# Clean-up of trivially met waits and leftover code: routed gather loop on GpSimd, PSUM ring fills on TensorE, edge-column views on VectorE

A Trainium2 kernel in raw Bass, reviewed for correctness before it was run.

## The reference

~~~python
import numpy as np
import jax
import jax.numpy as jnp
def _softmax(x, axis=-1):
    return jax.nn.softmax(x, axis=axis)
def _gelu(x):
    return jax.nn.gelu(x, approximate=True)
def _silu(x):
    return jax.nn.silu(x)
def _sigmoid(x):
    return jax.nn.sigmoid(x)
def _layernorm(x, axis=-1, eps=1e-05):
    m = jnp.mean(x, axis=axis, keepdims=True)
    v = jnp.var(x, axis=axis, keepdims=True)
    return (x - m) / jnp.sqrt(v + eps)
def _scatter_add(tgt, idx, src, axis=0):
    return tgt.at[idx].add(src)
def _segment_sum(src, seg, n):
    return jax.ops.segment_sum(src, seg, n)
kernel_name = 'mk_seq_preln_d1_jaxref_r4_7b0c52'
def setup_inputs(seed: int=0):
    np.random.seed(seed)
    _w = jnp.asarray
    def _L0_attn_setup():
        import jax, jax.numpy as jnp
        import numpy as np
        HID = 256
        NH = 4
        HD = HID // NH
        KS = 4
        C = 64
        EPS = 1e-05
        B = 4
        L = 1024
        def _causal_dwconv(x, w):
            xc = jnp.moveaxis(x, 1, 2)
            y = jax.lax.conv_general_dilated(xc, w, window_strides=(1,), padding=[(w.shape[-1] - 1, 0)], dimension_numbers=('NCH', 'OIH', 'NCH'), feature_group_count=w.shape[0])
            return jnp.moveaxis(jax.nn.silu(y), 1, 2)
        def _forward(x, Wq, Wk, Wv, Wb, conv_q, conv_k, conv_v, g, Wo):
            Bx, Lx, _ = x.shape
            N = Lx // C
            q = _causal_dwconv(x @ Wq, conv_q).reshape(Bx, Lx, NH, HD)
            k = _causal_dwconv(x @ Wk, conv_k).reshape(Bx, Lx, NH, HD)
            v = _causal_dwconv(x @ Wv, conv_v).reshape(Bx, Lx, NH, HD)
            q = q / jnp.linalg.norm(q, axis=-1, keepdims=True)
            k = k / jnp.linalg.norm(k, axis=-1, keepdims=True)
            beta = jax.nn.sigmoid(x @ Wb)
            Q = q.reshape(Bx, N, C, NH, HD)
            K = k.reshape(Bx, N, C, NH, HD)
            V = v.reshape(Bx, N, C, NH, HD)
            bta = beta.reshape(Bx, N, C, NH, 1)
            Kb = K * bta
            Vb = V * bta
            A = jnp.einsum('bnihd,bnjhd->bnij', Kb, K)
            T0 = jnp.eye(C, dtype=x.dtype) - jnp.tril(A, -1)
            col = jnp.arange(C)
            def body(i, T):
                row = jax.lax.dynamic_slice_in_dim(T, i, 1, axis=2)[:, :, 0]
                acc = jnp.einsum('bnj,bnjc->bnc', row, T)
                new_row = jnp.where(col < i, row + acc, row)
                return jax.lax.dynamic_update_slice_in_dim(T, new_row[:, :, None, :], i, axis=2)
            T = jax.lax.fori_loop(1, C, body, T0)
            W = jnp.einsum('bnij,bnjhd->bnihd', T, Kb)
            U = jnp.einsum('bnij,bnjhd->bnihd', T, Vb)
            def chunk_step(S, inp):
                q_i, k_i, w_i, u0 = inp
                Sd = jnp.diagonal(S, axis1=-2, axis2=-1)
                u_i = u0 - w_i * Sd[:, None]
                o_inter = q_i * Sd[:, None]
                A_i = jnp.tril(jnp.einsum('bchd,bchd->bc', q_i, k_i))
                o_intra = A_i[:, :, None, None] * u_i
                S = S + jnp.einsum('bchd,bche->bhde', k_i, u_i)
                return (S, o_inter + o_intra)
            xs = tuple((jnp.moveaxis(a, 1, 0) for a in (Q, K, W, U)))
            S0 = jnp.zeros((Bx, NH, HD, HD), x.dtype)
            S, O = jax.lax.scan(chunk_step, S0, xs)
            o = jnp.moveaxis(O, 0, 1).reshape(Bx, Lx, NH, HD)
            o = o * jax.lax.rsqrt(jnp.mean(o * o, axis=-1, keepdims=True) + EPS) * g
            out = o.reshape(Bx, Lx, NH * HD) @ Wo
            return (out, S)
        def _reference_tuple_inner(x, Wq, Wk, Wv, Wb, conv_q, conv_k, conv_v, g, Wo):
            return _forward(x, Wq, Wk, Wv, Wb, conv_q, conv_k, conv_v, g, Wo)
        key = jax.random.key(seed)
        ks = jax.random.split(key, 9)
        return {'x': jax.random.normal(ks[0], (B, L, HID), jnp.float32), 'Wq': jax.random.normal(ks[1], (HID, HID), jnp.float32) * 0.02, 'Wk': jax.random.normal(ks[2], (HID, HID), jnp.float32) * 0.02, 'Wv': jax.random.normal(ks[3], (HID, HID), jnp.float32) * 0.02, 'Wb': jax.random.normal(ks[4], (HID, NH), jnp.float32) * 0.02, 'conv_q': jax.random.normal(ks[5], (HID, 1, KS), jnp.float32) * 0.5, 'conv_k': jax.random.normal(ks[6], (HID, 1, KS), jnp.float32) * 0.5, 'conv_v': jax.random.normal(ks[7], (HID, 1, KS), jnp.float32) * 0.5, 'g': jnp.ones((HD,), jnp.float32), 'Wo': jax.random.normal(ks[8], (HID, HID), jnp.float32) * 0.02}
    _L0_attn_in = _L0_attn_setup()
    def _L0_ffn_setup():
        import jax, jax.numpy as jnp
        import numpy as np
        D = 256
        F = 4 * D
        E = 8
        NS = 2
        TOP_K = 2
        B, S = (2, 256)
        key = jax.random.key(seed)
        ks = jax.random.split(key, 7)
        w = 1.0 / np.sqrt(D)
        wf = 1.0 / np.sqrt(F)
        return {'x': jax.random.normal(ks[0], (B, S, D), jnp.float32), 'centroids': jax.random.normal(ks[1], (E, D), jnp.float32) * w, 'routing_bias': jnp.zeros((E,), jnp.float32), 'Wfc_r': jax.random.normal(ks[2], (E, F, D), jnp.float32) * w, 'Wproj_r': jax.random.normal(ks[3], (E, D, F), jnp.float32) * wf, 'Wfc_sh': jax.random.normal(ks[4], (NS, F, D), jnp.float32) * w, 'Wproj_sh': jax.random.normal(ks[5], (NS, D, F), jnp.float32) * wf}
    _L0_ffn_in = _L0_ffn_setup()
    _d = {'L0_attn_x': _L0_attn_in['x'], 'L0_attn_Wq': _L0_attn_in['Wq'], 'L0_attn_Wk': _L0_attn_in['Wk'], 'L0_attn_Wv': _L0_attn_in['Wv'], 'L0_attn_Wb': _L0_attn_in['Wb'], 'L0_attn_conv_q': _L0_attn_in['conv_q'], 'L0_attn_conv_k': _L0_attn_in['conv_k'], 'L0_attn_conv_v': _L0_attn_in['conv_v'], 'L0_attn_g': _L0_attn_in['g'], 'L0_attn_Wo': _L0_attn_in['Wo'], 'L0_ffn_centroids': _L0_ffn_in['centroids'], 'L0_ffn_routing_bias': _L0_ffn_in['routing_bias'], 'L0_ffn_Wfc_r': _L0_ffn_in['Wfc_r'], 'L0_ffn_Wproj_r': _L0_ffn_in['Wproj_r'], 'L0_ffn_Wfc_sh': _L0_ffn_in['Wfc_sh'], 'L0_ffn_Wproj_sh': _L0_ffn_in['Wproj_sh']}
    _x0 = _d['L0_attn_x']
    _d['L0_attn_x'] = jax.random.normal(jax.random.fold_in(jax.random.key(seed), 1), (2, 2048, 256), dtype=_x0.dtype)
    del _x0
    return _d
def reference(L0_attn_x, L0_attn_Wq, L0_attn_Wk, L0_attn_Wv, L0_attn_Wb, L0_attn_conv_q, L0_attn_conv_k, L0_attn_conv_v, L0_attn_g, L0_attn_Wo, L0_ffn_centroids, L0_ffn_routing_bias, L0_ffn_Wfc_r, L0_ffn_Wproj_r, L0_ffn_Wfc_sh, L0_ffn_Wproj_sh):
    def _L0_attn_ref(x, Wq, Wk, Wv, Wb, conv_q, conv_k, conv_v, g, Wo):
        import jax, jax.numpy as jnp
        import numpy as np
        HID = 256
        NH = 4
        HD = HID // NH
        KS = 4
        C = 64
        EPS = 1e-05
        B = 4
        L = 1024
        def _causal_dwconv(x, w):
            xc = jnp.moveaxis(x, 1, 2)
            y = jax.lax.conv_general_dilated(xc, w, window_strides=(1,), padding=[(w.shape[-1] - 1, 0)], dimension_numbers=('NCH', 'OIH', 'NCH'), feature_group_count=w.shape[0])
            return jnp.moveaxis(jax.nn.silu(y), 1, 2)
        def _forward(x, Wq, Wk, Wv, Wb, conv_q, conv_k, conv_v, g, Wo):
            Bx, Lx, _ = x.shape
            N = Lx // C
            q = _causal_dwconv(x @ Wq, conv_q).reshape(Bx, Lx, NH, HD)
            k = _causal_dwconv(x @ Wk, conv_k).reshape(Bx, Lx, NH, HD)
            v = _causal_dwconv(x @ Wv, conv_v).reshape(Bx, Lx, NH, HD)
            q = q / jnp.linalg.norm(q, axis=-1, keepdims=True)
            k = k / jnp.linalg.norm(k, axis=-1, keepdims=True)
            beta = jax.nn.sigmoid(x @ Wb)
            Q = q.reshape(Bx, N, C, NH, HD)
            K = k.reshape(Bx, N, C, NH, HD)
            V = v.reshape(Bx, N, C, NH, HD)
            bta = beta.reshape(Bx, N, C, NH, 1)
            Kb = K * bta
            Vb = V * bta
            A = jnp.einsum('bnihd,bnjhd->bnij', Kb, K)
            T0 = jnp.eye(C, dtype=x.dtype) - jnp.tril(A, -1)
            col = jnp.arange(C)
            def body(i, T):
                row = jax.lax.dynamic_slice_in_dim(T, i, 1, axis=2)[:, :, 0]
                acc = jnp.einsum('bnj,bnjc->bnc', row, T)
                new_row = jnp.where(col < i, row + acc, row)
                return jax.lax.dynamic_update_slice_in_dim(T, new_row[:, :, None, :], i, axis=2)
            T = jax.lax.fori_loop(1, C, body, T0)
            W = jnp.einsum('bnij,bnjhd->bnihd', T, Kb)
            U = jnp.einsum('bnij,bnjhd->bnihd', T, Vb)
            def chunk_step(S, inp):
                q_i, k_i, w_i, u0 = inp
                Sd = jnp.diagonal(S, axis1=-2, axis2=-1)
                u_i = u0 - w_i * Sd[:, None]
                o_inter = q_i * Sd[:, None]
                A_i = jnp.tril(jnp.einsum('bchd,bchd->bc', q_i, k_i))
                o_intra = A_i[:, :, None, None] * u_i
                S = S + jnp.einsum('bchd,bche->bhde', k_i, u_i)
                return (S, o_inter + o_intra)
            xs = tuple((jnp.moveaxis(a, 1, 0) for a in (Q, K, W, U)))
            S0 = jnp.zeros((Bx, NH, HD, HD), x.dtype)
            S, O = jax.lax.scan(chunk_step, S0, xs)
            o = jnp.moveaxis(O, 0, 1).reshape(Bx, Lx, NH, HD)
            o = o * jax.lax.rsqrt(jnp.mean(o * o, axis=-1, keepdims=True) + EPS) * g
            out = o.reshape(Bx, Lx, NH * HD) @ Wo
            return (out, S)
        def _reference_tuple_inner(x, Wq, Wk, Wv, Wb, conv_q, conv_k, conv_v, g, Wo):
            return _forward(x, Wq, Wk, Wv, Wb, conv_q, conv_k, conv_v, g, Wo)
        return _reference_tuple_inner(x, Wq, Wk, Wv, Wb, conv_q, conv_k, conv_v, g, Wo)[0]
    def _L0_ffn_ref(x, centroids, routing_bias, Wfc_r, Wproj_r, Wfc_sh, Wproj_sh):
        import jax, jax.numpy as jnp
        import numpy as np
        D = 256
        F = 4 * D
        E = 8
        NS = 2
        TOP_K = 2
        B, S = (2, 256)
        raw = jnp.einsum('bsd,ed->bse', x, centroids)
        routing_scores = jax.nn.sigmoid(raw)
        balanced = jax.nn.sigmoid(raw + routing_bias)
        _, top_idx = jax.lax.top_k(balanced, TOP_K)
        gathered = jnp.take_along_axis(routing_scores, top_idx, axis=-1)
        top_w = jax.nn.softmax(gathered, axis=-1)
        combine = jnp.sum(jax.nn.one_hot(top_idx, E, dtype=x.dtype) * top_w[..., None], axis=-2)
        h_sh = jax.nn.gelu(jnp.einsum('bsd,nfd->bsnf', x, Wfc_sh), approximate=False)
        shared_out = jnp.einsum('bsnf,ndf->bsd', h_sh, Wproj_sh)
        h_r = jax.nn.gelu(jnp.einsum('bsd,efd->bsef', x, Wfc_r), approximate=False)
        expert_out = jnp.einsum('bsef,edf->bsed', h_r, Wproj_r)
        routed_out = jnp.einsum('bsed,bse->bsd', expert_out, combine)
        return x + shared_out + routed_out
    x = L0_attn_x
    x = x + _L0_attn_ref(_layernorm(x, axis=-1), L0_attn_Wq, L0_attn_Wk, L0_attn_Wv, L0_attn_Wb, L0_attn_conv_q, L0_attn_conv_k, L0_attn_conv_v, L0_attn_g, L0_attn_Wo)
    x = x + _L0_ffn_ref(_layernorm(x, axis=-1), L0_ffn_centroids, L0_ffn_routing_bias, L0_ffn_Wfc_r, L0_ffn_Wproj_r, L0_ffn_Wfc_sh, L0_ffn_Wproj_sh)
    return x
_drawn_inputs = setup_inputs
def setup_inputs(seed=0):
    import zlib
    import numpy as np
    out = dict(_drawn_inputs(seed))
    spreads = {'L0_attn_g': (1.0, 0.2), 'L0_ffn_routing_bias': (0.0, 0.1)}
    factors = {}
    for name, (base, spread) in spreads.items():
        noise = np.random.default_rng([zlib.crc32(name.encode()), seed]).standard_normal(out[name].shape)
        drawn = base * np.exp(spread * noise) if base else spread * noise
        out[name] = jnp.asarray(drawn.astype(out[name].dtype))
    for name, factor in factors.items():
        out[name] = (out[name] * factor).astype(out[name].dtype)
    return out
~~~

## The kernel before

This version passed the check below.

Parts that the change does not touch are left out, as marked.

~~~python
from contextlib import ExitStack
import numpy as np
import concourse.bass as bass
from concourse import mybir
ALU = mybir.AluOpType
ACT = mybir.ActivationFunctionType
F32 = mybir.dt.float32
F16 = mybir.dt.float16
I32 = mybir.dt.int32
AX_X = mybir.AxisListType.X
P = 128
BATCH, SEQ, D = 2, 2048, 256
TOK = BATCH * SEQ
NH, HD = 4, 64
CH = 64
TAPS = 4
EPS = 1e-5
DB = D // P
GRP = 512
GT = GRP // P
GROUPS = TOK // GRP
ROUNDS = GROUPS // BATCH
GCH = GRP // CH
LEVELS = 6
FF = 1024
FB = FF // P
N_SH, N_RT, TOPK = 2, 8, 2
SLOTS = N_SH + N_RT
PIECE = 1024
PIECES = 2 * DB * FF // PIECE
XT = 256
XB = XT // P
X_TILES = TOK // XT
R_TILES = TOK * TOPK // XT + N_RT
TTOK = TOK // P
IDX_COLS = R_TILES * XB
X_SCALE = 256.0
W_SCALE = 256.0
H_SCALE = 64.0
class Ring:
    def __init__(self, banks, fills, sem_full, sem_empty):
        self.banks, self.fills = banks, fills
        self.at = {name: i for i, (name, _) in enumerate(fills)}
# ... lines 44 to 50 left out
    def empty(self, n, name):
        i = self.at[name]
        e = self.fills[i][1]
        return self.sem_empty[e], n * self.count[e] + self.rank[i] + 1
    def free(self, n, name):
        i = self.at[name]
        if i >= len(self.banks):
# ... lines 58 to 61 left out
FRONT_FILLS = (
# ... lines 63 to 68 left out
BACK_FILLS = (
# ... lines 70 to 76 left out
)
def has(n, k):
    n = val(n)
    return not isinstance(n, int) or n >= k
# ... lines 81 to 138 left out
def build(nc, x, w_qkv, w_beta, conv_w, g_col, w_o, cent, bias, w_ffn,
          ident, lvl_masks, eye2, block_tri, row_iota, tile_iota, pref, tok_id, out):
    ctx = ExitStack()
    with ctx:
        def sb(name, shape, dt=F32):
            return ctx.enter_context(nc.sbuf_tensor(name, shape, dt))
        def sem(name):
            return ctx.enter_context(nc.semaphore(name))
        base_d = nc.dram_tensor("base_d", (TOK, D), F32).ap()
        x2n_d = nc.dram_tensor("x2n_d", (TOK, D), F32).ap()
        acc_d = nc.dram_tensor("acc_d", (TOK, D), F32).ap()
        ys_d = nc.dram_tensor("ys_d", (R_TILES * XT, D), F32).ap()
        rows_d = nc.dram_tensor("rows_d", (P * IDX_COLS, 1), I32).ap()
        W = sb("W", [P, SLOTS * PIECES, 2, PIECE], F16)
# ... lines 153 to 207 left out
        for _ in range(4):
            tile, at = carve(arena, at, (D,))
            acc.append(tile)
            tile, at = carve(arena, at, (TOPK, D))
            yrow.append(tile)
        lastidx = sb("lastidx", [P, 4, TOPK], I32)
# ... lines 214 to 222 left out
        half_neg = early(32)
        xt = [early(GT, D) for _ in range(BATCH)]
        sq = early(2, GT, D)
        xn = sq[:, 0]
        xnT = sq[:, 1].rearrange("p k d -> p (k d)").rearrange("p (d t) -> p d t", d=DB)
        pre = [early(3 * DB, GRP + TAPS - 1) for _ in range(BATCH)]
        qkvT = early(3 * DB, GRP)
        raw = early(3, GT, D)
        KbT = sq[:, 0].rearrange("p k d -> p (k d)").rearrange("p (d t) -> p d t", d=DB)
        KT = [early(DB, GRP) for _ in range(BATCH)]
        QT = [early(DB, GRP) for _ in range(BATCH)]
        Kb = [early(GT, D) for _ in range(BATCH)]
        Vb = [early(GT, D) for _ in range(BATCH)]
        AT = sq[:, 1, 0:2].rearrange("p k d -> p (k d)").rearrange("p (k t) -> p k t", k=GT)
        CT = [early(LEVELS - 1, GT, P) for _ in range(BATCH)]
        X = [early(GT, P) for _ in range(BATCH)]
        XTr = [early(GT, P) for _ in range(BATCH)]
        Y = early(GT, P)
        prod = early(4, GRP)
        Wc = early(2, DB, GCH, BATCH)
        PR = early(2, DB, GCH)
        Sd = [early(DB, GCH + 1) for _ in range(BATCH)]
        qk = early(DB, GCH, BATCH)
        wu = early(DB, GCH, BATCH)
        oT = early(DB, GRP)
        ob = early(GT, D)
# ... lines 249 to 261 left out
        ps = ctx.enter_context(nc.psum_tensor("ps", [P, 8, 512], F32))
        small = ps[:, 7, :]
        beta_ps = small[:, 0:GT * NH]
        corr_ps = small[:, 32:32 + GCH * BATCH]
        logit_ps = small[:, 64:64 + GT * N_RT]
        const_in = sem("const_in")
        consts_made = sem("consts_made")
        wo_scaled = sem("wo_scaled")
        x_in = [sem(f"x_in{b}") for b in range(BATCH)]
        stats = sem("stats")
        moments = sem("moments")
# ... lines 273 to 310 left out
        logits_kept = sem("logits_kept")
        tokens_out = [sem(f"tokens_out{b}") for b in range(BATCH)]
        w_in = sem("w_in")
        w_scaled = sem("w_scaled")
# ... lines 315 to 339 left out
        rows_out = sem("rows_out")
        x_gathered = [sem(f"x_gathered{b}") for b in range(2)]
        scat_copied = sem("scat_copied")
        scattered = [sem(f"scattered{b}") for b in range(2)]
# ... lines 344 to 353 left out
        SH_PIECES = N_SH * PIECES
        assert SH_PIECES == GROUPS
        N_CONST = 10
# ... lines 357 to 362 left out
        def piece(n, half):
            return W[:, n:n + 1, half, :] if isinstance(n, int) else W[:, bass.ds(n, 1), half, :]
        def weight(slot, k, half, cols):
            if isinstance(slot, int):
                return W[:, slot * PIECES + k, half, cols]
            return W[:, bass.ds(slot + k, 1), half, cols].rearrange("p a n -> p (a n)")
        def x_there(t):
            if is_routed(t):
                return x_gathered[parity(t)], 16 * XB * (half(t) + 1)
            return x_loaded[parity(t)], 16 * (half(t) + 1)
        def settled(eng, s, value):
# ... lines 374 to 377 left out
        def _(sp):
# ... lines 379 to 388 left out
            def store(b, it, more):
# ... lines 390 to 399 left out
                elif b == 0:
                    sp.wait_ge(w_split, n + 1)
                    sp.dma_start(wstage[:, 0, :], w_ffn[n + 1]).then_inc(w_in, 16)
            with sp.Fori(0, ROUNDS - 1) as it:
                for b in range(BATCH):
                    store(b, it, True)
            for b in range(BATCH):
                store(b, ROUNDS - 1, False)
            for b in range(BATCH):
                sp.wait_ge(tokens_out[b], 32 * ROUNDS)
            for e in (kept, pe_idle, act_idle):
# ... lines 411 to 414 left out
            def load_tile(t):
                b = parity(t)
                if has(t, 2):
                    sp.wait_ge(x_turned, val(t) - 1)
                sp.dma_start(xg[b], rows_of(x2n_d, t)).then_inc(x_loaded[b], 16)
                if has(t, 2):
                    sp.wait_ge(y_out, 2 * val(t) - 2)
                sp.dma_start(bt[b], rows_of(base_d, t)).then_inc(base_in[b], 16)
            def load_weights(u):
                b = parity(u)
                if has(u, 2):
                    sp.wait_ge(rw_low, val(u) - 1)
                src = w_ffn[bass.ds(val(u) + SH_PIECES, 1)].rearrange("a p n -> p (a n)")
# ... lines 428 to 433 left out
            for t in range(2):
                load_tile(t)
                load_weights(t)
            with sp.Fori(0, X_TILES // 2 - 1) as k:
                for j in range(2):
                    t = Num(2 * k + j, j)
# ... lines 440 to 451 left out
            def store_routed(i):
                t = i + X_TILES if isinstance(i, int) else Num(i.v + X_TILES, i.par)
                b = parity(i)
                sp.wait_ge(y_out, unit_of_routed(val(i)) + 1)
                dst = ys_d[bass.ds(val(i) * XT, XT), :].rearrange("(k p) d -> p k d", p=P)
                sp.dma_start(dst, yo[b]).then_inc(y_stored[b], 16)
            with sp.Fori(0, R_TILES // 2) as k:
                for j in range(2):
                    store_routed(Num(2 * k + j, j))
            for b in range(2):
                sp.wait_ge(y_stored[b], 16 * (X_TILES + R_TILES) // 2)
            def load_acc(t, b):
                sp.dma_start(acc[b], acc_d[bass.ds(t * P, P), :]).then_inc(acc_in[b], 16)
            for b in range(4):
                load_acc(b, b)
            with sp.Fori(0, TTOK // 4 - 1) as k:
                for b in range(4):
                    sp.wait_ge(combined, 2 * (4 * k + b) + 2)
# ... lines 470 to 479 left out
        def _(pool):
            pool.memset(ones, 1.0).then_inc(consts_made, 1)
            pool.memset(half_neg, -0.5).then_inc(consts_made, 1)
            for b in range(BATCH):
                pool.memset(pre[b], 0.0).then_inc(consts_made, 1)
                pool.memset(Sd[b], 0.0).then_inc(consts_made, 1)
            pool.wait_ge(consts_made, 6)
            pool.wait_ge(const_in, 16 * 9)
            def front(b, it):
# ... lines 489 to 502 left out
                pool.wait_ge(*fr.empty(n, "AT"))
                if has(n, 2):
                    pool.wait_ge(*bk.full(n - 2, f"Y{LEVELS - 1}"))
                for s in range(LEVELS):
                    dst = XTr[b] if s == 0 else CT[b][:, s - 1]
                    m = masks[:, s].unsqueeze(1).to_broadcast([P, GT, P])
                    if s == 0:
                        if has(n, 2):
                            pool.wait_ge(*bk.full(n - 2, "UT1"))
                    pool.tensor_tensor(dst, AT, m, ALU.mult).then_inc(masked, 1)
                yield
            def back(b, it):
                n = 2 * it + b
                for _ in range(LEVELS + 1):
                    yield
                pool.wait_ge(*bk.empty(n, "otok1"))
                pool.tensor_tensor(osq, ob, ob, ALU.mult).then_inc(o_sq, 1)
                pool.wait_ge(o_sum, 2 * n + 2)
                pool.tensor_tensor(oss.rearrange("p k h -> p (k h)"), oss.rearrange("p k h -> p (k h)"),
                                   half_neg[:, 0:GT * NH], ALU.pow).then_inc(o_rms, 1)
                yield
                pool.wait_ge(stats2, 3 * n + 3)
                pool.tensor_tensor(rstd2, rstd2, half_neg[:, 0:GT], ALU.pow).then_inc(rstd2_ready, 1)
                pool.wait_ge(x2n_ready, GT * n + GT)
                pool.tensor_tensor(xt[b], xt[b], x2n, ALU.add).then_inc(base_ready, 1)
                settled(pool, w_in, 16 * (n + 1))
                wsplit = wstage[:, 0, :]
                pool.tensor_scalar(wsplit, wsplit, W_SCALE, None, ALU.mult).then_inc(w_scaled, 1)
                pool.wait_ge(w_scaled, 2 * n + 1)
                hi = W[:, bass.ds(n, 1), 0, :]
                lo = W[:, bass.ds(n, 1), 1, :]
                f32 = wsplit.rearrange("p (a n) -> p a n", a=1)
                pool.tensor_copy(hi, f32).then_inc(w_scaled, 1)
                pool.wait_ge(w_scaled, 2 * n + 2)
                pool.tensor_tensor(lo, f32, hi, ALU.subtract).then_inc(w_split, 1)
                yield
            def idle():
                yield
            run_stages(pool, front, back)
            pool.memset(idx[:], 0).then_inc(rows_zeroed, 1)
            pool.wait_ge(rows_zeroed, 1)
            pool.dma_start(rows_d.rearrange("(p c) a -> p (c a)", p=P), idx[:]).then_inc(rows_out, 16)
            pool.wait_ge(rows_out, 16)
            pool.wait_ge(routed, 1)
            pool.wait_ge(route_in, 96)
            def scatter(t, b, first):
                if not first:
                    pool.wait_ge(scattered[b], 16 * TOPK * t.half)
                for c in range(TOPK):
                    pool.tensor_copy(scat[:, b, c:c + 1], adr[:, c, bass.ds(t.v, 1)]).then_inc(scat_copied, 1)
                pool.tensor_copy(scat[:, b, TOPK:], tid[:, bass.ds(t.v, 1)]).then_inc(scat_copied, 1)
                settled(pool, scat_copied, 3 * t.v + 3)
                for c in range(TOPK):
                    pool.indirect_dma_start(
                        out=rows_d, out_offset=bass.IndirectOffsetOnAxis(ap=scat[:, b, c:c + 1], axis=0),
                        in_=scat[:, b, TOPK:], in_offset=None).then_inc(scattered[b], 16)
            for b in range(2):
                scatter(Num(b, b, 0), b, True)
            with pool.Fori(1, TTOK // 2) as k:
                for b in range(2):
                    scatter(Num(2 * k + b, b, k), b, False)
            def gather(i, b, h):
                pool.wait_ge(x_turned, i + X_TILES - 1)
                pool.wait_ge(x_gathered[b], 32 * h)
                pool.tensor_copy(gath[:, b, :], idx[:, bass.ds(i * XB, XB)]).then_inc(gath_copied, 1)
                settled(pool, gath_copied, i + 1)
                for c in range(XB):
                    pool.indirect_dma_start(
                        out=xg[b][:, c], out_offset=None, in_=x2n_d,
                        in_offset=bass.IndirectOffsetOnAxis(ap=gath[:, b, c:c + 1], axis=0)).then_inc(x_gathered[b], 16)
            pool.wait_ge(idx_in, 16)
            with pool.Fori(0, R_TILES // 2) as k:
                for b in range(2):
                    gather(2 * k + b, b, k)
            for b in range(2):
                pool.wait_ge(y_stored[b], 16 * (X_TILES + R_TILES) // 2)
            def fetch(t, b, first):
                if not first:
                    pool.wait_ge(combined, 2 * t - 6)
                pool.tensor_copy(lastidx[:, b, :], pos_i[:, :, bass.ds(t, 1)].rearrange("p a b -> p (a b)")).then_inc(gath_copied, 1)
                settled(pool, gath_copied, R_TILES + t + 1)
                for c in range(TOPK):
                    pool.indirect_dma_start(
                        out=yrow[b][:, c], out_offset=None, in_=ys_d,
                        in_offset=bass.IndirectOffsetOnAxis(ap=lastidx[:, b, c:c + 1], axis=0)).then_inc(y_in[b], 16)
            for b in range(4):
                fetch(b, b, True)
            with pool.Fori(1, TTOK // 4) as k:
                for b in range(4):
                    fetch(4 * k + b, b, False)
        @block.scalar
        def _(act):
            act.wait_ge(consts_made, 6)
            act.wait_ge(const_in, 16 * 9)
            def front(b, it):
                n = 2 * it + b
                yield
                if has(n, 1):
                    act.wait_ge(masked, LEVELS * n)
                for d in range(DB):
                    act.wait_ge(*fr.full(n, f"xnT{d}"))
                    act.copy(xnT[:, d], fr.bank(f"xnT{d}")).then_inc(fr.empty(n, f"xnT{d}")[0], 1)
                act.wait_ge(beta_mm, n + 1)
                if has(n, 1):
                    act.wait_ge(beta_ready, n)
                act.activation(th.rearrange("p k h -> p (k h)"), beta_ps, ACT.Tanh, scale=0.5).then_inc(beta_tanh, 1)
                act.wait_ge(history, n + 1)
                for m in range(3 * DB):
# ... lines 611 to 618 left out
                yield
                if has(n, 1):
                    act.wait_ge(*fr.full(n - 1, "QT1"))
                for c in range(2):
# ... lines 623 to 629 left out
                act.wait_ge(sumsq, n + 1)
                if has(n, 2):
                    act.wait_ge(qk_ready, n - 1)
                for c, dst in (("K", KT[b]), ("Kb", KbT)):
                    for d in range(DB):
                        name = f"{c}T{d}"
# ... lines 636 to 641 left out
            def back(b, it):
# ... lines 643 to 648 left out
                yield
                if has(n, 1):
                    act.wait_ge(*bk.full(n - 1, "x2nT1"))
                    act.wait_ge(base_ready, n)
# ... lines 653 to 675 left out
            def x_high_half(t):
                b = parity(t)
                act.wait_ge(x_turned, val(t) + 1)
                if has(t, 2):
                    act.wait_ge(up_done, 4 * units_through(val(t) - 2, is_routed(t)))
                act.activation(xs[b][:, 0].rearrange("p d t -> p (d t)"), ps[:, 6, :], ACT.Copy,
                               scale=X_SCALE).then_inc(x_high, 1)
            def unit(u):
                b = parity(u)
                n = val(u)
                def gelu(c):
                    act.wait_ge(up_done, 4 * n + c + 1)
                    act.activation(ps[:, c, :], ps[:, c, :], ACT.Gelu,
                                   scale=1.0 / (X_SCALE * W_SCALE)).then_inc(gelu_done, 1)
                def high(c):
                    act.wait_ge(gelu_done, 4 * n + c + 1)
                    act.activation(hs[b][:, 0, 2 * c:2 * c + 2].rearrange("p f t -> p (f t)"), ps[:, c, :],
                                   ACT.Copy, scale=H_SCALE).then_inc(h_high, 1)
                gelu(0)
                if has(u, 2):
                    act.wait_ge(down_done, n - 1)
                for c in range(1, 4):
                    gelu(c)
                    high(c - 1)
                high(3)
            def weights_high(u):
                b = parity(u)
                act.wait_ge(rw_in[b], 16 * (half(u) + 1))
                act.activation(piece(val(u) + SH_PIECES, 0), wstage[:, b:b + 1, :], ACT.Copy,
                               scale=W_SCALE).then_inc(rw_high, 1)
            expert_stages(act, turn=x_high_half, unit=unit, weights=weights_high)
        @block.tensor
        def _(pe):
            pe.wait_ge(consts_made, 6)
            pe.wait_ge(const_in, 16 * 9)
            def fill(ring, n, name):
                pe.wait_ge(*ring.free(n, name))
                return ring.bank(name)
            def front(b, it):
                n = 2 * it + b
                yield
                pe.wait_ge(xn_ready, GT * (n + 1))
                for d in range(DB):
                    to = fill(fr, n, f"xnT{d}")
                    for k in range(GT):
                        last = pe.transpose(to[:, k * P:(k + 1) * P], xn[:, k, d * P:(d + 1) * P], idt[:])
                    last.then_inc(fr.sem_full, 1)
                for d in range(DB):
                    pe.wait_ge(*fr.empty(n, f"xnT{d}"))
                if has(n, 1):
                    pe.wait_ge(beta_tanh, n)
                for k in range(GT):
                    for d in range(DB):
                        last = pe.matmul(beta_ps[:, k * NH:(k + 1) * NH], xnT[:, d, k * P:(k + 1) * P], wb[:, d],
                                         start=(d == 0), stop=(d == DB - 1))
                last.then_inc(beta_mm, 1)
                for m in range(3 * DB):
                    to = fill(fr, n, f"proj{m}")
                    for d in range(DB):
                        last = pe.matmul(to, wqkv[:, d, m * P:(m + 1) * P], xnT[:, d],
                                         start=(d == 0), stop=(d == DB - 1))
                    last.then_inc(fr.sem_full, 1)
                yield
                yield
                for c in range(3):
                    pe.wait_ge(silu_done, n * 3 * DB + DB * c + DB)
                    for h in range(2):
                        to = fill(fr, n, f"tok{c}{h}")
                        for k in range(2):
                            for d in range(DB):
                                last = pe.transpose(to[:, k * D + d * P:k * D + (d + 1) * P],
                                                    qkvT[:, DB * c + d, (2 * h + k) * P:(2 * h + k + 1) * P], idt[:])
                        last.then_inc(fr.sem_full, 1)
# ... lines 749 to 760 left out
                for k in range(GT):
                    for d in range(DB):
                        last = pe.matmul(to[:, k * P:(k + 1) * P], KT[b][:, d, k * P:(k + 1) * P],
                                         KbT[:, d, k * P:(k + 1) * P], start=(d == 0), stop=(d == DB - 1))
                last.then_inc(fr.sem_full, 1)
# ... lines 766 to 771 left out
            def back(b, it):
# ... lines 773 to 804 left out
                for d in range(DB):
                    last = pe.matmul(corr_ps[:, 0:GCH * (b + 1)], ones, qk[:, d, :, 0:b + 1].rearrange("p a b -> p (a b)") if b + 1 == BATCH else qk[:, d, :, 0],
                                     start=(d == 0), stop=(d == DB - 1))
                last.then_inc(corr_mm, 1)
# ... lines 809 to 841 left out
                for d in range(DB):
                    pe.wait_ge(*bk.empty(n, f"x2nT{d}"))
                if has(n, 1):
                    pe.wait_ge(logits_kept, n)
                for k in range(GT):
# ... lines 847 to 859 left out
            def turn(t):
                b = parity(t)
                pe.wait_ge(*x_there(t))
                if has(t, 1):
                    pe.wait_ge(x_low, val(t))
                for d in range(DB):
                    for c in range(XB):
                        last = pe.transpose(ps[:, 6, d * XT + c * P:d * XT + (c + 1) * P],
                                            xg[b][:, c, d * P:(d + 1) * P], idt[:])
                last.then_inc(x_turned, 1)
            def up(u, t, slot):
                n, b = val(u), parity(t)
                pe.wait_ge(x_low, val(t) + 1)
                for c in range(4):
                    if has(u, 1):
                        pe.wait_ge(h_low, 4 * n - 3 + c)
                    for f in range(2):
                        cols = slice((2 * c + f) * P, (2 * c + f + 1) * P)
                        parts = [(d, hw, hx) for d in range(DB) for hw, hx in ((0, 0), (0, 1), (1, 0))]
                        for q, (d, hw, hx) in enumerate(parts):
                            last = pe.matmul(ps[:, c, f * XT:(f + 1) * XT], weight(slot, d, hw, cols), xs[b][:, hx, d],
                                             start=(q == 0), stop=(q == len(parts) - 1))
                    last.then_inc(up_done, 1)
            def down(u, slot):
                n, b = val(u), parity(u)
                pe.wait_ge(h_low, 4 * n + 4)
                if has(u, 2):
                    pe.wait_ge(y_out, n - 1)
                for c in range(XB):
                    parts = [(f, hh, hw) for f in range(FB) for hh, hw in ((0, 0), (0, 1), (1, 0))]
                    for q, (f, hh, hw) in enumerate(parts):
                        cols = slice(f % 4 * D, (f % 4 + 1) * D)
                        last = pe.matmul(ps[:, 4 + b, c * D:(c + 1) * D], hs[b][:, hh, f, c * P:(c + 1) * P],
                                         weight(slot, DB + f // 4, hw, cols), start=(q == 0), stop=(q == len(parts) - 1))
                last.then_inc(down_done, 1)
            turn(0)
# ... lines 896 to 907 left out
            shared_tile(1)
            with pe.Fori(1, X_TILES // 2 - 1) as k:
                for j in range(2):
                    shared_tile(Num(2 * k + j, j, k))
# ... lines 912 to 920 left out
            routed_up(0, 0, 0)
            with pe.Fori(0, R_TILES // 2 - 1) as k:
                for j in range(2):
                    i = 2 * k + j
                    routed_up(i + 1, 1 - j, k + j)
                    down(Num(unit_of_routed(i), j), expert_of(i))
            i = R_TILES - 2
            routed_up(i + 1, 1, R_TILES // 2 - 1)
            down(Num(unit_of_routed(i), 0), expert_of(i))
            down(Num(unit_of_routed(i + 1), 1), expert_of(i + 1))
        @block.vector
        def _(dve):
# ... lines 933 to 946 left out
            def front(b, it):
# ... lines 948 to 959 left out
                dve.wait_ge(rstd_ready, n + 1)
                if has(n, 1):
                    dve.wait_ge(*fr.full(n - 1, "AT"))
                for k in range(GT):
# ... lines 964 to 968 left out
                for pair in range(3):
                    for t in range(TAPS - 1):
                        for m in (DB * pair, DB * pair + 1):
                            if t == 0:
                                dve.wait_ge(*fr.empty(n, f"proj{m}"))
                            else:
                                dve.wait_ge(conv_step, base + conv_order(m, t - 1))
                            dve.scalar_tensor_tensor(qkvT[:, m], pre[b][:, m, t:t + GRP], cw[:, m, t:t + 1],
# ... lines 977 to 990 left out
                dve.wait_ge(*fr.empty(n, "tok21"))
                if has(n, 2):
                    dve.wait_ge(*bk.full(n - 2, "UT1"))
                dve.tensor_tensor(heads(Vb[b]), heads(raw[:, 2]), bt, ALU.mult).then_inc(normed_v, 1)
                dve.wait_ge(squares, n + 1)
                dve.tensor_reduce(ssq.rearrange("p a k h -> p (a k h)"),
                                  sq.rearrange("p a k (h e) -> p (a k h) e", h=NH), AX_X, ALU.add).then_inc(sumsq, 1)
                dve.wait_ge(rnorm, n + 1)
                def rn(c):
                    return ssq[:, c].rearrange("p k h -> p (k h)").unsqueeze(2).to_broadcast([P, GT * NH, HD])
                dve.tensor_tensor(heads(raw[:, 1]), heads(raw[:, 1]), rn(1), ALU.mult).then_inc(normed, 1)
                dve.wait_ge(normed, 4 * n + 1)
                dve.tensor_tensor(heads(Kb[b]), heads(raw[:, 1]), bt, ALU.mult).then_inc(normed, 1)
                dve.tensor_tensor(heads(raw[:, 0]), heads(raw[:, 0]), rn(0), ALU.mult).then_inc(normed, 2)
                yield
                for d in range(DB):
                    name = f"QT{d}"
                    dve.wait_ge(*fr.full(n, name))
                    dve.tensor_copy(QT[b][:, d], fr.bank(name)).then_inc(fr.empty(n, name)[0], 1)
                yield
                dve.wait_ge(masked, LEVELS * n + 1)
                dve.tensor_tensor(XTr[b], XTr[b], idt[:].unsqueeze(1).to_broadcast([P, GT, P]), ALU.add).then_inc(x0t_ready, 1)
                dve.wait_ge(*fr.full(n, "X"))
                dve.tensor_copy(X[b].rearrange("p k t -> p (k t)"), fr.bank("X")).then_inc(fr.empty(n, "X")[0], 1)
                yield
            def back(b, it):
                n = 2 * it + b
                flat = lambda a: a.rearrange("p k t -> p (k t)")
                for s in range(1, LEVELS):
                    if s < LEVELS - 1:
                        dve.wait_ge(*bk.full(n, f"Z{s}"))
                        dve.tensor_tensor(flat(X[b]), flat(X[b]), bk.bank(f"Z{s}"), ALU.add).then_inc(bk.empty(n, f"Z{s}")[0], 1)
                    dve.wait_ge(*bk.full(n, f"ZT{s}"))
                    dve.tensor_tensor(flat(XTr[b]), flat(XTr[b]), bk.bank(f"ZT{s}"), ALU.add).then_inc(bk.empty(n, f"ZT{s}")[0], 1)
                    if s == LEVELS - 1:
                        dve.wait_ge(*bk.empty(n, f"ZT{s}"))
                        dve.scalar_tensor_tensor(XTr[b], XTr[b], 3.0, minus2i.unsqueeze(1).to_broadcast([P, GT, P]),
                                                 ALU.mult, ALU.add).then_inc(tt_ready, 1)
                    yield
                if b + 1 == BATCH:
                    edge_k = KT[b].rearrange("p d (c t) -> p d c t", t=CH)[:, :, :, 0:b + 1]
                    edge_q = QT[b].rearrange("p d (c t) -> p d c t", t=CH)[:, :, :, 0:b + 1]
                else:
                    edge_k = KT[b].rearrange("p d (c t) -> p d c t", t=CH)[:, :, :, 0:b + 1]
                    edge_q = QT[b].rearrange("p d (c t) -> p d c t", t=CH)[:, :, :, 0:b + 1]
                if has(n, 1):
                    dve.wait_ge(corr_mm, n)
                dve.tensor_tensor(qk[:, :, :, 0:b + 1], edge_q, edge_k, ALU.mult).then_inc(qk_ready, 1)
                for i, w in enumerate(("W", "U")):
                    for d in range(DB):
                        name = f"{w}T{d}"
                        dve.wait_ge(*bk.full(n, name))
                        dve.tensor_tensor(prod[:, DB * i + d], bk.bank(name), KT[b][:, d], ALU.mult).then_inc(edge_cols, 1)
                        dve.tensor_copy(Wc[:, i, d, :, 0:b + 1],
                                        bk.bank(name).rearrange("p (c t) -> p c t", t=CH)[:, :, 0:b + 1]).then_inc(bk.empty(n, name)[0], 1)
                dve.wait_ge(edge_cols, 4 * n + 4)
                dve.tensor_reduce(PR.rearrange("p a d c -> p (a d c)"),
                                  prod.rearrange("p a (c t) -> p (a c) t", t=CH), AX_X, ALU.add).then_inc(chunk_sums, 1)
                yield
                dve.tensor_copy(Sd[b][:, :, 0:1], Sd[b][:, :, GCH:GCH + 1]).then_inc(carry, 1)
                dve.wait_ge(chunk_sums, n + 1)
                dve.tensor_scalar(PR[:, 0], PR[:, 0], -1.0, 1.0, ALU.mult, ALU.add).then_inc(one_minus, 1)
                dve.wait_ge(one_minus, n + 1)
                dve.wait_ge(carry, n + 1)
                for d in range(DB):
                    dve.tensor_tensor_scan(Sd[b][:, d, 1:GCH + 1], PR[:, 0, d], PR[:, 1, d], Sd[b][:, d, 0:1],
                                           ALU.mult, ALU.add).then_inc(scanned, 1)
                dve.wait_ge(scanned, DB * (n + 1))
                if has(n, 1):
                    dve.wait_ge(logit_mm, n)
                before = Sd[b][:, :, 0:GCH].unsqueeze(3)
                oc = oT.rearrange("p d (c t) -> p d c t", t=CH)
                dve.tensor_tensor(oc, QT[b].rearrange("p d (c t) -> p d c t", t=CH),
                                  before.to_broadcast([P, DB, GCH, CH]), ALU.mult).then_inc(edge_u, 1)
                e = b + 1
                dve.wait_ge(*bk.empty(n, "UT1"))
                dve.tensor_tensor(wu[:, :, :, 0:e], Wc[:, 0, :, :, 0:e], before.to_broadcast([P, DB, GCH, e]),
                                  ALU.mult).then_inc(edge_u, 1)
                dve.wait_ge(edge_u, 4 * n + 2)
                dve.tensor_tensor(wu[:, :, :, 0:e], Wc[:, 1, :, :, 0:e], wu[:, :, :, 0:e], ALU.subtract).then_inc(edge_u, 1)
                dve.wait_ge(edge_u, 4 * n + 3)
# ... lines 1072 to 1099 left out
                dve.wait_ge(logit_mm, n + 1)
                dve.tensor_copy(logits[:, bass.ds(b * (TTOK // BATCH) + GT * it, GT), :],
                                logit_ps.rearrange("p (k e) -> p k e", e=N_RT)).then_inc(logits_kept, 1)
                yield
# ... lines 1104 to 1157 left out
            dve.scalar_tensor_tensor(adr[:], lane[:], float(IDX_COLS), adr[:], ALU.mult, ALU.add).then_inc(routed, 1)
            tiles = r["tc"].unsqueeze(2).to_broadcast([P, R_TILES, N_RT])
            ends = r["tb"].unsqueeze(1).to_broadcast([P, R_TILES, N_RT])
            then(dve.tensor_tensor(r["cmpt"], ends, tiles, ALU.is_le))
            then(dve.tensor_reduce(r["es"], r["cmpt"], AX_X, ALU.add))
# ... lines 1163 to 1180 left out
            def y_shared(u, t):
                n, b, e = val(u), parity(t), parity(u)
                dve.wait_ge(down_done, n + 1)
                if e == 0:
                    dve.wait_ge(base_in[b], 16 * (half(t) + 1))
                    if has(t, 2):
                        dve.wait_ge(y_stored[b], 16 * half(t))
                else:
                    dve.wait_ge(y_out, n)
                flat = lambda a: a.rearrange("p k d -> p (k d)")
                dve.scalar_tensor_tensor(flat(yo[b]), ps[:, 4 + e, :], 1.0 / (H_SCALE * W_SCALE),
                                         flat(bt[b] if e == 0 else yo[b]), ALU.mult, ALU.add).then_inc(y_out, 1)
            def y_routed(u, i):
                n, b = val(u), parity(u)
# ... lines 1195 to 1200 left out
            def combine(t, b, k):
                dve.wait_ge(acc_in[b], 16 * (k + 1))
                dve.wait_ge(y_in[b], 32 * (k + 1))
                for c in range(TOPK):
                    if c:
                        dve.wait_ge(combined, 2 * t + c)
                    dve.scalar_tensor_tensor(acc[b], yrow[b][:, c], wtop[:, c, bass.ds(t, 1)], acc[b],
                                             ALU.mult, ALU.add).then_inc(combined, 1)
            with dve.Fori(0, TTOK // 4) as k:
                for b in range(4):
                    combine(4 * k + b, b, k)
# ... lines 1212 to 1214 left out
def run_stages(eng, front, back):
    for _ in front(0, 0):
        pass
    weave(front(1, 0), back(0, 0))
    with eng.Fori(0, ROUNDS - 1) as it:
        weave(front(0, it + 1), back(1, it))
        weave(front(1, it + 1), back(0, it + 1))
    for _ in back(1, ROUNDS - 1):
        pass
def constants():
    i = np.arange(P)
    same = (i[:, None] // CH) == (i[None, :] // CH)
    masks = np.zeros((P, LEVELS, P), np.float32)
    for s in range(LEVELS):
# ... lines 1229 to 1234 left out
    def row(a):
        return np.ascontiguousarray(np.broadcast_to(np.asarray(a, np.float32), (P, len(a))))
    return {
        "ident": eye, "lvl_masks": masks, "eye2": -2.0 * eye, "block_tri": before,
        "row_iota": row(XT * np.arange(X_TILES)), "tile_iota": row(np.arange(R_TILES)),
        "pref": row(N_RT - np.arange(N_RT)),
        "tok_id": (P * np.arange(TTOK)[None, :] + i[:, None]).astype(np.int32),
    }
def laid_out(i):
# ... lines 1244 to 1250 left out
    return {
# ... lines 1252 to 1255 left out
        "g_col": split(np.tile(i["L0_attn_g"], NH)[:, None])[:, :, 0],
# ... lines 1257 to 1261 left out
_ORDER = ["x", "w_qkv", "w_beta", "conv_w", "g_col", "w_o", "cent", "bias", "w_ffn",
          "ident", "lvl_masks", "eye2", "block_tri", "row_iota", "tile_iota", "pref", "tok_id"]
def kernel(**inputs):
    import concourse.bacc as bacc
    from concourse.bass_utils import run_bass_kernel_spmd
    arrays = {**laid_out({k: np.asarray(v) for k, v in inputs.items()}), **constants()}
    nc = bacc.Bacc("TRN2", target_bir_lowering=False, num_devices=1)
    args = [nc.dram_tensor(f"in_{n}", arrays[n].shape, mybir.dt.from_np(arrays[n].dtype), kind="ExternalInput").ap()
            for n in _ORDER]
    out = nc.dram_tensor("out", (TOK, D), F32, kind="ExternalOutput").ap()
    build(nc, *args, out)
    feed = {f"in_{n}": np.ascontiguousarray(arrays[n]) for n in _ORDER}
    r = run_bass_kernel_spmd(nc, [feed], core_ids=[0])
    return r.results[0]["out"].reshape(BATCH, SEQ, D)
~~~

## The change

The edit removes code that does no work. The first routed gather into each buffer and the first fill of each PSUM ring bank no longer wait for a predecessor that does not exist, so the gather loop is peeled by one trip and `fill` gets a guard. The gather wait is written in terms of `XB` instead of a literal. An unused generator and a branch with two identical arms are folded away, and the instructions that compute stay the same.

~~~diff
--- before.py
+++ after.py
@@ -535,10 +535,8 @@
                 pool.tensor_copy(hi, f32).then_inc(w_scaled, 1)
                 pool.wait_ge(w_scaled, 2 * n + 2)
                 pool.tensor_tensor(lo, f32, hi, ALU.subtract).then_inc(w_split, 1)
                 yield
-            def idle():
-                yield
             run_stages(pool, front, back)
             pool.memset(idx[:], 0).then_inc(rows_zeroed, 1)
             pool.wait_ge(rows_zeroed, 1)
             pool.dma_start(rows_d.rearrange("(p c) a -> p (c a)", p=P), idx[:]).then_inc(rows_out, 16)
@@ -562,17 +560,20 @@
                 for b in range(2):
                     scatter(Num(2 * k + b, b, k), b, False)
             def gather(i, b, h):
                 pool.wait_ge(x_turned, i + X_TILES - 1)
-                pool.wait_ge(x_gathered[b], 32 * h)
+                if has(h, 1):
+                    pool.wait_ge(x_gathered[b], 16 * XB * h)
                 pool.tensor_copy(gath[:, b, :], idx[:, bass.ds(i * XB, XB)]).then_inc(gath_copied, 1)
                 settled(pool, gath_copied, i + 1)
                 for c in range(XB):
                     pool.indirect_dma_start(
                         out=xg[b][:, c], out_offset=None, in_=x2n_d,
                         in_offset=bass.IndirectOffsetOnAxis(ap=gath[:, b, c:c + 1], axis=0)).then_inc(x_gathered[b], 16)
             pool.wait_ge(idx_in, 16)
-            with pool.Fori(0, R_TILES // 2) as k:
+            for b in range(2):
+                gather(b, b, 0)
+            with pool.Fori(1, R_TILES // 2) as k:
                 for b in range(2):
                     gather(2 * k + b, b, k)
             for b in range(2):
                 pool.wait_ge(y_stored[b], 16 * (X_TILES + R_TILES) // 2)
@@ -708,9 +709,10 @@
         def _(pe):
             pe.wait_ge(consts_made, 6)
             pe.wait_ge(const_in, 16 * 9)
             def fill(ring, n, name):
-                pe.wait_ge(*ring.free(n, name))
+                if has(n, 1) or ring.at[name] >= len(ring.banks):
+                    pe.wait_ge(*ring.free(n, name))
                 return ring.bank(name)
             def front(b, it):
                 n = 2 * it + b
                 yield
@@ -1026,14 +1028,9 @@
                         dve.wait_ge(*bk.empty(n, f"ZT{s}"))
                         dve.scalar_tensor_tensor(XTr[b], XTr[b], 3.0, minus2i.unsqueeze(1).to_broadcast([P, GT, P]),
                                                  ALU.mult, ALU.add).then_inc(tt_ready, 1)
                     yield
-                if b + 1 == BATCH:
-                    edge_k = KT[b].rearrange("p d (c t) -> p d c t", t=CH)[:, :, :, 0:b + 1]
-                    edge_q = QT[b].rearrange("p d (c t) -> p d c t", t=CH)[:, :, :, 0:b + 1]
-                else:
-                    edge_k = KT[b].rearrange("p d (c t) -> p d c t", t=CH)[:, :, :, 0:b + 1]
-                    edge_q = QT[b].rearrange("p d (c t) -> p d c t", t=CH)[:, :, :, 0:b + 1]
+                edge_k, edge_q = (m[b].rearrange("p d (c t) -> p d c t", t=CH)[:, :, :, 0:b + 1] for m in (KT, QT))
                 if has(n, 1):
                     dve.wait_ge(corr_mm, n)
                 dve.tensor_tensor(qk[:, :, :, 0:b + 1], edge_q, edge_k, ALU.mult).then_inc(qk_ready, 1)
                 for i, w in enumerate(("W", "U")):
~~~

## The check

The check is the build for the chip, then a run in the instruction-level simulator with its race detector on. The run must end, and the outputs must be finite and agree with the reference within bounds. The ways it can end:

A. it passes
B. a data race: two accesses to the same memory (SBUF, PSUM or DRAM) that nothing orders, a PSUM bank conflict among them
C. a semaphore race: a wait that different increments can meet, or an increment or clear that is not ordered with a wait and can change what the wait sees
D. deadlock or hang: instructions wait on each other for ever, whether the build finds the cycle, the simulator stops, or the run times out
E. NaN or inf turns up in an output or on the way
F. wrong values: finite, but they differ from the reference by more than the check allows
G. a read of memory that was never written or still holds another tile's data, or an access out of bounds
H. the build refuses the kernel: no space, an operand or instruction that the hardware rules do not allow, or a check of the builder such as low-precision accumulation
I. the chip stops the program with an error

## The review, before the run

**Ring fills on TensorE (most risk).** `fill` now waits only under `if has(n, 1) or ring.at[name] >= len(ring.banks)`. Three cases cover every call.
- For `n` a loop expression, `has` returns True and the wait stays. The static calls with `n` = 1 or 15 (`front(1, 0)`, `back(1, ROUNDS - 1)`) also keep it.
- For `n` = 0 and a fill at or past the bank count, the bank was already used in the same pass. The second clause keeps the wait.
- For `n` = 0 and a fill inside the first lap, the wait is dropped. `empty(n, name)` gives `n * self.count[e] + self.rank[i] + 1`. If a first-lap fill names its predecessor in pass `n - 1`, the value is `-count + rank + 1`. Rank is below count, so this is at most 0, and the wait was likely met from the start.

Nothing earlier writes those banks. The visible start-up work (memsets and constant loads) is in SBUF, and the expert stage takes banks 0 to 6 only after the token stages. The Trainium skill's PSUM page makes a same-bank overlap of two engines an error, but a bank's first fill has no partner to overlap. Operand readiness has its own waits, such as `xn_ready`, `fr.empty(n, f"xnT{d}")` and `silu_done`. A wait for a non-positive value cannot have carried any of it.

The body of `free` is partly hidden, so this is the place that deserves the least trust. `Ring` takes only its own banks, fills and semaphores, so a cross-ring wait in that branch is unlikely.

**Gather counts.** `R_TILES` is 4096·2/256 + 8 = 40. The old loop made 20 trips of two gathers. The new code makes two static gathers, then `Fori(1, 20)`, 19 trips of two, for 40 in the same order. `gath_copied` still reaches 40, and `fetch` continues from `R_TILES + t + 1`. Each gather issues `XB` = 2 DMAs of 16, so `x_gathered[b]` rises by 32 per use. `16 * XB * h` equals the old `32 * h`, and PE's `16 * XB * (half(t) + 1)` still matches.

**Reuse of `gath` and `xg`.** With h = 0 the dropped wait was for 0. From h = 1 the wait for 32h covers both earlier DMAs on that parity before `gath[:, b, :]` is rewritten. That is the full count the DMA page of the Trainium skill requires before landed data can be relied on.

`xg[b]` is guarded by `x_turned >= i + X_TILES - 1`, that is 15 for i = 0 and 16 for i = 1. These mean tile 14 has left `xg[0]` and tile 15 has left `xg[1]`. For later i the count covers the turn of tile i − 2 on the same buffer. `idx_in` is still awaited before the peeled pair.

**Static forms.** `bass.ds(i * XB, XB)` with an integer start has precedents in `load_acc(b, b)` and `fetch(b, b, True)`. `settled` already receives integers from the peeled `scatter`. `has(h, 1)` is False for literal 0 and True for the loop variable.

**Edge views on VectorE.** Both old arms were identical text. The generator unpacks in the order `(KT, QT)`, so `edge_k` comes from `KT[b]` and `edge_q` from `QT[b]`, with the same slice `0:b + 1`. Its `m` is local to the generator. Shapes and operands are unchanged.

**Removed `idle`.** It is local to the GpSimd block, and no visible line uses it. `run_stages(pool, front, back)` does not. A use in the hidden part of GpSimd's `front` would be a NameError at build, but nothing suggests one.

**Numerics and initial contents.** No arithmetic, dtype, allocation or DMA shape changes. No read gains an unwritten source.

Chances: A 95%, B 1%, C 1%, D 1%, E 0.2%, F 0.5%, G 0.3%, H 0.8%, I 0.2%.

Forecast: A

## The result

The version passed the check.

## Which parts matter

Each of these was run through the same check:

- the change without its part at lines 539 to 540 (from `def idle():`) of the kernel before: passed the check
- the change without its part at lines 566 to 566 (from `pool.wait_ge(x_gathered[b], 32 * h)`) of the kernel before: passed the check
- the change without its part at lines 712 to 712 (from `pe.wait_ge(*ring.free(n, name))`) of the kernel before: passed the check

## Why

The change passes because the parts that touch waits remove only ones that should have been met already, and the rest is a rewrite of equal text. Three parts were left out one at a time, and each of those versions passed too. None of the three is needed for the result, and none of the three harms it.

**Ring fills on TensorE.** The new guard is `if has(n, 1) or ring.at[name] >= len(ring.banks):`. Since `has` returns `not isinstance(n, int) or n >= k`, the wait is dropped only where `n` is the plain integer 0. In `run_stages` those calls are `front(0, 0)` and `back(0, 0)`.

Within them, a fill past the bank count keeps its wait through the second clause. A fill inside the first lap has no earlier fill in its own ring. If `free` names the predecessor of pass `n - 1`, then `empty` gives `n * self.count[e] + self.rank[i] + 1` with `n` = −1. That is at most 0, because a rank is below its count.

The small slip here would be to write `if has(n, 1):` alone. On the first pass, every fill past the first lap would then lose its own wait for its bank to be read out. Where no other wait covers that, TensorE could write a bank that ScalarE or VectorE is still reading. The Trainium skill's PSUM page states that this overlap is an error on the chip and returns wrong data. That slip was not run.

**Routed gathers.** `R_TILES` is 4096·2/256 + 8 = 40. The two peeled gathers and 19 trips of two in `pool.Fori(1, R_TILES // 2)` make 40, as before. `gath_copied` therefore stands at 40 after the gathers, which `settled(pool, gath_copied, R_TILES + t + 1)` in `fetch` relies on.

Inside the loop `h` is the loop variable, so `has(h, 1)` is always True and the wait `16 * XB * h` stands. It equals the old `32 * h`. Only gathers of h earlier uses of that buffer can have been issued at that point, so the value is the full count of them.

The buffer `xg[b]` is also held by `pool.wait_ge(x_turned, i + X_TILES - 1)`, which the change leaves alone. It asks for 15 at i = 0 and 16 at i = 1. Tile 14 has then been turned out of `xg[0]`, and tile 15 out of `xg[1]`.

A slip would be to peel the pair and leave the loop at `Fori(0, ...)`. There would be 42 gathers. In the loop's first trip, the wait for 0 would let `gath[:, b, :]` be rewritten while the peeled gather's DMAs could still be reading it. `gath_copied` would also run two ahead of what `fetch` expects. That was not run.

The version with the peel and the old `pool.wait_ge(x_gathered[b], 32 * h)` passed. The guard therefore only spares a wait for 0.

**Edge views on VectorE.** Both old arms were the same text. The new line is unpacked at once in the order `(KT, QT)` with `m[b]`, so each name holds the same view as before. A fixed index in place of `b` would have taken the wrong batch's keys for one of the two batches (not run).

**The unused `idle`.** Both the version that keeps it and the one that drops it build and pass, so no line that the build runs calls it.

**Not settled.** The peel and the edge views were not left out on their own; they are covered by the pass of the whole. The body of `free` is left out above, so the exact value of the dropped wait is inferred. A pass with and without the wait shows that nothing in the checked run depended on it, not what number it held.

## On a chip

A simulator pass says nothing of a chip's real DMA and engine timing, and no run on a chip is shown. The ordering should carry over: the wait for `16 * XB * h` is for a full count, which the DMA page cited in the review gives as the only value that means all data has landed, and every fill of a ring bank after its first keeps its wait in the code.

## The review in hindsight

The forecast was right. The step that decided it was the case split on `fill`: loop-expression `n`, `n` = 0 past the bank count, and `n` = 0 in the first lap. It found that the second clause of the guard keeps, on the first pass, the waits of those fills whose bank already had a fill. The gather count (2 + 19·2 = 40) and the `x_turned` values 15 and 16 closed the other doubtful place.

There is a real slip, and it does no harm. The review gives `n` = 15 for `back(1, ROUNDS - 1)`. `GROUPS` is 4096/512 = 8 and `ROUNDS` is 4, so `n` is 2·3 + 1 = 7. Since 7 is still at least 1, `has(n, 1)` holds and the conclusion stands.

The review marked the hidden part of `free` as the place of least trust. That was fair: the run that kept the unconditional wait passed as well, which agrees with the inference without showing the value.

## What to carry to other kernels

When a wait is made conditional, list every call that can make the condition false, and for each ask whether the buffer already had a user, in the same pass or before it. A first-pass test alone is not enough for a ring whose banks come round more than once per pass. When a loop is peeled, recount the total trips and every semaphore total that a later wait builds on. A wait on a semaphore shared by several DMAs that can be in flight together should still ask for the full count of all of them issued so far.
